# A change to a kernel

A Trainium2 kernel in Tile for eight cores. Each change is traced through the code before it is run; then its result is given, and at the end why.

## The inputs

From the reference program:

~~~python
kernel_name = 'mk_perceiver_d1_seqx_r8_d2a0ea'
~~~

The reference program's inputs, by name, type and shape, before any split over the cores:

~~~text
x: bfloat16 [128, 32, 128]
ctx_768: bfloat16 [128, 257, 96]
L0_xattn_Wq: bfloat16 [128, 1024]
L0_xattn_Wk: bfloat16 [96, 1024]
L0_xattn_Wv: bfloat16 [96, 1024]
L0_xattn_Wo: bfloat16 [1024, 128]
L0_xattn_bo: bfloat16 [128]
L0_attn_mix_k: bfloat16 [1, 1, 128]
L0_attn_mix_v: bfloat16 [1, 1, 128]
L0_attn_mix_r: bfloat16 [1, 1, 128]
L0_attn_W_key: bfloat16 [128, 128]
L0_attn_W_value: bfloat16 [128, 128]
L0_attn_W_receptance: bfloat16 [128, 128]
L0_attn_W_output: bfloat16 [128, 128]
L0_attn_time_decay: bfloat16 [16]
L0_attn_time_first: bfloat16 [16]
L0_ffn_Wr: bfloat16 [8, 128]
L0_ffn_br: bfloat16 [8]
L0_ffn_W1: bfloat16 [8, 512, 128]
L0_ffn_b1: bfloat16 [8, 512]
L0_ffn_W2: bfloat16 [8, 128, 512]
L0_ffn_b2: bfloat16 [8, 128]
~~~

## The kernel

This version passes the check below.

~~~python
from contextlib import nullcontext
from concourse import mybir
from concourse.masks import make_identity
dt = mybir.dt
F = mybir.ActivationFunctionType
A = mybir.AluOpType
AX = mybir.AxisListType
BF, FP = dt.bfloat16, dt.float32
G = 2
NB = 8
RAW = 2
SLOW = False
URG = 13
def input_shard_spec():
    ax = ("core_a", "core_b", "hbm")
    return {"x": (ax, None, None), "ctx_768": (ax, None, None)}
class K:
    pass
def load(nc, ins, cp):
    k = K()
    V, S, T, P, D = nc.vector, nc.scalar, nc.tensor, nc.gpsimd, nc.sync
    def c(shape, d, name):
        return cp.tile(shape, d, name=name)
    k.c = c
    k.x = c([128, G, 2, 128], BF, "x_in")
    k.wkT = c([128, 8, 96], BF, "wkT")
    k.wqT = c([128, 8, 128], BF, "wqT")
    k.wvT = c([128, 8, 96], BF, "wvT")
    k.ctxA = c([128, 16, 2, 128], BF, "ctxA")
    k.ctx = c([128, 16, 2, 96], BF, "ctx")
    k.cl = c([16, 96], BF, "cl")
    k.clw = c([1, RAW, 96], BF, "clw")
    k.clb = c([128, 16, 96], BF, "clb")
    k.wo = c([128, 8, 128], BF, "wo")
    k.bo_b = c([128, 128], BF, "bo_b")
    k.rwn = c([128, 4, 128], BF, "rwn")
    k.sm = c([48, 128], BF, "sm")
    k.td = c([1, 2, 16], BF, "td")
    k.wr = c([8, 129], BF, "wr")
    k.b2 = c([8, 128], BF, "b2")
    k.w1n = c([128, 32, 128], BF, "w1n")
    def ctx_load(eng, lo, hi):
        eng.dma_start(out=k.ctx[:, lo:hi].rearrange("p b j e -> p b (j e)"),
                      in_=ins["ctx_768"][lo:hi, 0:256, :].rearrange("b (p j) e -> p b (j e)", j=2))
    D.dma_start_transpose(k.wkT[:], ins["L0_xattn_Wk"][:, :])
    S.dma_start(out=k.x[:].rearrange("p a i c -> p a (i c)"),
                in_=ins["x"][:, :, :].flatten().rearrange("(a p ic) -> p a ic", a=G, p=128))
    S.dma_start(out=k.cl[:], in_=ins["ctx_768"][:, 256, :])
    D.dma_start_transpose(k.wqT[:], ins["L0_xattn_Wq"][:, :])
    for j in range(2):
        S.dma_start(out=k.ctxA[:, 0:RAW, j, 0:96],
                    in_=ins["ctx_768"][0:RAW, 0:256, :].rearrange("b (p j) e -> p b j e", j=2)[:, :, j])
    S.dma_start(out=k.clw[:], in_=ins["ctx_768"][0:RAW, 256, :].unsqueeze(0))
    D.dma_start(out=k.clb[:, RAW:], in_=ins["ctx_768"][RAW:, 256, :].partition_broadcast(128))
    ctx_load(D, RAW, 4)
    ctx_load(D, 4, 8)
    D.dma_start_transpose(k.wvT[:], ins["L0_xattn_Wv"][:, :])
    D.dma_start(out=k.wo[:], in_=ins["L0_xattn_Wo"][:, :].rearrange("(j p) c -> p j c", p=128))
    ctx_load(D, 8, 16)
    for n, w in enumerate(("W_key", "W_value", "W_receptance", "W_output")):
        D.dma_start(out=k.rwn[:, n, :], in_=ins["L0_attn_" + w][:, :])
    S.preload_act_table_set("natural_log_exp_and_others")
    return k
def load_small(nc, k, ins):
    P = nc.gpsimd
    for n, w in enumerate(("mix_k", "mix_v", "mix_r")):
        P.dma_start(out=k.sm[n:n + 1, :], in_=ins["L0_attn_" + w][0, :, :])
    P.dma_start(out=k.sm[3:35, :], in_=ins["L0_ffn_b1"][:, :].rearrange("e (c f) -> (e c) f", f=128))
    P.dma_start(out=k.td[:, 0, :], in_=ins["L0_attn_time_decay"][:].unsqueeze(0))
    P.dma_start(out=k.td[:, 1, :], in_=ins["L0_attn_time_first"][:].unsqueeze(0))
    P.dma_start(out=k.bo_b[:], in_=ins["L0_xattn_bo"][:].partition_broadcast(128))
def load_w1(nc, k, ins):
    P = nc.gpsimd
    for q in range(4):
        P.dma_start(out=k.w1n[:, 8 * q:8 * q + 8, :],
                    in_=ins["L0_ffn_W1"][2 * q:2 * q + 2, :, :].rearrange("e (c f) d -> f (e c) d", f=128))
    P.dma_start(out=k.wr[:, 0:128], in_=ins["L0_ffn_Wr"][:, :])
    P.dma_start(out=k.wr[:, 128:129], in_=ins["L0_ffn_br"][:].unsqueeze(1))
    P.dma_start(out=k.b2[:], in_=ins["L0_ffn_b2"][:, :])
def setup(nc, k, ps):
    c = k.c
    V, S, T, P, D = nc.vector, nc.scalar, nc.tensor, nc.gpsimd, nc.sync
    wz = c([128, 512], BF, "wz")
    V.memset(wz[:], 0.0)
    warm = ps.tile([128, 512], FP, name="warm", tag="psO", bufs=2)
    for _ in range(16):
        T.matmul(warm[:], lhsT=wz[:, 0:128], rhs=wz[:], start=True, stop=True)
    k.ident = c([128, 128], BF, "ident")
    make_identity(nc, k.ident[:])
    k.identf = c([128, 128], FP, "identf")
    P.tensor_copy(k.identf[:], k.ident[:])
    k.eps = c([128, 1], FP, "eps")
    V.memset(k.eps[:], 1e-5)
    V.memset(k.ctxA[:, :, :, 97:128], 0.0)
    V.memset(k.ctxA[:, :, :, 96:97], 1.0)
    k.ones = c([128, 128], BF, "ones")
    V.memset(k.ones[:], 0.0)
    V.memset(k.ones[0:1, :], 1.0)
    k.ln20 = c([128, 1], FP, "ln20")
    V.memset(k.ln20[:], -13.862943611198906)
    k.onec = c([128, 1], BF, "onec")
    V.memset(k.onec[:], 1.0)
    k.clr = c([128, RAW, 97], BF, "clr")
    V.memset(k.clr[:], 0.0)
    V.memset(k.clr[0:1, :, 96:97], 1.0)
    k.ctxT = c([128, 16, 2, 128], BF, "ctxT")
    k.M = c([128, 16, 128], BF, "M")
    V.memset(k.M[:, :, 96:128], 0.0)
    k.clT = c([128, 16], FP, "clT")
    k.clZ = c([128, 16], BF, "clZ")
    V.memset(k.clT[:], 0.0)
    V.memset(k.clZ[:], 0.0)
    k.os = [c([128, 2, 4, 128], BF, f"os{n}") for n in range(3)]
    for t in k.os:
        V.memset(t[:, :, :, 96:128], 0.0)
    k.VO = c([128, 16, 128], BF, "VO")
    V.memset(k.VO[96:128], 0.0)
    k.VOs = c([128, 128], BF, "VOs")
    V.memset(k.VOs[96:128, :], 0.0)
    k.q = [c([128, 16, 2, 128], BF, f"q{g}") for g in range(G)]
    k.OT = [c([128, NB, 512], BF, f"OT{g}") for g in range(G)]
    k.hs = [c([128, 4, 256], BF, f"hs{n}") for n in range(3)]
    k.xbo = c([128, G, 2, 128], FP, "xbo")
    k.rwT = c([128, 4, 128], BF, "rwT")
    k.woT = k.rwT[:, 3, :]
    k.w1m = c([128, 32, 128], BF, "w1m")
    k.w1T = c([128, 32, 128], BF, "w1T")
    k.w2T = c([128, 4, 1024], BF, "w2T")
    k.xn3 = [c([128, 2, 128], FP, f"xn3_{g}") for g in range(G)]
    k.x2T = [c([128, NB, 33], BF, f"x2T{g}") for g in range(G)]
    k.ekp = [c([128, NB, 33], FP, f"ekp{g}") for g in range(G)]
    k.ebp = [c([128, NB, 33], FP, f"ebp{g}") for g in range(G)]
    for g in range(G):
        for t in (k.x2T[g], k.ekp[g], k.ebp[g]):
            V.memset(t[:, :, 0:1], 0.0)
        V.memset(k.xn3[g][:, :, 0:1], 1.0)
def cl_prep(nc, k, ps):
    pc = ps.tile([96, 16], BF, name="pc", tag="mm", bufs=2)
    nc.tensor.transpose(pc[:], k.cl[:], k.ident[0:16, 0:16])
    nc.vector.tensor_copy(k.clT[0:96, :], pc[:])
    nc.vector.tensor_copy(k.clZ[0:96, RAW:], pc[:, RAW:])
def ctx_raw(nc, k, ps, lo, hi):
    for lo in range(lo, hi, 2):
        pt = ps.tile([128, 2, 2, 128], BF, name="pct", tag="mm", bufs=2)
        for b in range(2):
            for j in range(2):
                nc.tensor.transpose(pt[:, b, j, :], k.ctxA[:, lo + b, j, :], k.ident[:])
        for b in range(2):
            nc.vector.tensor_scalar(k.ctxT[:, lo + b], pt[:, b], k.clT[:, lo + b:lo + b + 1], None, A.subtract)
def ctx_sub(nc, k, lo, hi):
    nc.gpsimd.tensor_tensor(k.ctxA[:, lo:hi, :, 0:96], k.ctx[:, lo:hi],
                            k.clb[:, lo:hi].unsqueeze(2).to_broadcast([128, hi - lo, 2, 96]), A.subtract)
def ctx_tr(nc, k, lo, hi):
    nc.sync.dma_start_transpose(k.ctxT[:, lo:hi].rearrange("e b j p -> e (b j) p"),
                                k.ctxA[:, lo:hi].rearrange("p b j e -> p (b j e)"))
def fold_q(nc, k, ps):
    for t in range(2):
        pm = ps.tile([128, 2, 512], FP, name="pm", tag="S", bufs=2)
        for a in range(2):
            for q in range(4):
                h = 2 * (4 * a + q) + t
                nc.tensor.matmul(pm[:, a, 96 * q:96 * q + 96], lhsT=k.wqT[64 * t:64 * t + 64, h // 2, :],
                                 rhs=k.wkT[64 * t:64 * t + 64, h // 2, :], start=True, stop=True)
        dst = k.M[:, :, 0:96].rearrange("p (a q t) e -> p t a q e", a=2, t=2)[:, t]
        src = pm[:, :, 0:384].rearrange("p a (q e) -> p a q e", e=96)
        for a in range(2):
            if t:
                nc.scalar.activation(dst[:, a], src[:, a], F.Copy, scale=0.125)
            else:
                nc.vector.tensor_scalar(dst[:, a], src[:, a], 0.125, None, A.mult)
def fold_v(nc, k, ps):
    for j in range(4):
        pm = ps.tile([96, 4, 128], FP, name="pvo", tag="mm", bufs=2)
        for q in range(4):
            h = 2 * (4 * (j // 2) + q) + j % 2
            r0 = 64 * (h % 2)
            nc.tensor.matmul(pm[:, q, :], lhsT=k.wvT[r0:r0 + 64, h // 2, :], rhs=k.wo[r0:r0 + 64, h // 2, :],
                             start=True, stop=True)
        dst = k.VO[0:96].rearrange("p (a q t) e -> p a t q e", a=2, t=2)[:, j // 2, j % 2]
        if j == 2:
            nc.vector.tensor_copy(dst, pm[:])
        else:
            nc.scalar.activation(dst, pm[:], F.Copy)
        yield
    pm = ps.tile([96, 128], FP, name="pvs", tag="mm", bufs=2)
    for j in range(8):
        nc.tensor.matmul(pm[:], lhsT=k.wvT[:, j, :], rhs=k.wo[:, j, :], start=(j == 0), stop=(j == 7))
    nc.vector.tensor_copy(k.VOs[0:96, :], pm[:])
    yield
def prep_rwkv(nc, k, ps):
    c = k.c
    V, S, T, P, D = nc.vector, nc.scalar, nc.tensor, nc.gpsimd, nc.sync
    tdr = c([1, 2, 16, 8], BF, "tdr")
    V.tensor_copy(tdr[:], k.td[:].unsqueeze(3).to_broadcast([1, 2, 16, 8]))
    one = c([1, 1], BF, "one")
    V.memset(one[:], 1.0)
    yield
    smT = ps.tile([128, 48], BF, name="smT", tag="mm", bufs=2)
    T.transpose(smT[:, 0:35], k.sm[0:35, :], k.ident[0:35, 0:35])
    ptd = ps.tile([128, 2], FP, name="ptd", tag="psO", bufs=2)
    for n in range(2):
        T.matmul(ptd[:, n:n + 1], lhsT=tdr[:, n, :, :].rearrange("o h e -> o (h e)"), rhs=one[:],
                 start=True, stop=True)
    yield
    k.cols = c([128, 35], FP, "cols")
    V.tensor_copy(k.cols[:], smT[:, 0:35])
    k.om = c([128, 3], FP, "om")
    V.tensor_scalar(k.om[:], k.cols[:, 0:3], -1.0, 1.0, A.mult, A.add)
    k.eu = c([128, 4], FP, "eu")
    S.activation(k.eu[:, 0:2], ptd[:], F.Exp)
    S.activation(k.eu[:, 2:3], k.eu[:, 0:1], F.Exp, scale=-1.0)
    yield
    yield
    k.wc = c([128, 3], FP, "wc")
    V.tensor_scalar(k.wc[:, 0:1], k.eu[:, 2:3], 1e-7, None, A.max)
    V.tensor_tensor(k.wc[:, 1:2], k.wc[:, 0:1], k.eu[:, 1:2], A.mult)
    V.tensor_scalar(k.wc[:, 2:3], k.wc[:, 0:1], 1e-6, None, A.mult)
    dec = c([128, 33], FP, "dec")
    V.tensor_scalar(dec[:], k.tio[:], k.eu[:, 0:1], 87.3, A.mult, A.is_le)
    V.tensor_scalar(dec[:], dec[:], k.wc[:, 0:1], None, A.mult)
    V.memset(dec[:, 0:1], 0.0)
    V.memset(dec[:, 32:33], 0.0)
    k.dec1 = dec
    yield
def pool_pre(nc, k):
    c, P = k.c, nc.gpsimd
    k.tio = c([128, 33], FP, "tio")
    P.iota(k.tio[:], [[1, 33]], base=0, channel_multiplier=0, allow_small_or_imprecise_dtypes=True)
    k.blk = c([128, 128], BF, "blk")
    P.memset(k.blk[:], 1.0)
    bv = k.blk[:].rearrange("p (h e) -> p h e", e=8)
    P.affine_select(out=bv, in_=bv, pattern=[[-8, 16], [0, 8]], compare_op=A.is_ge, fill=0.0, base=0,
                    channel_multiplier=1)
    P.affine_select(out=bv, in_=bv, pattern=[[8, 16], [0, 8]], compare_op=A.is_ge, fill=0.0, base=7,
                    channel_multiplier=-1)
    k.rank = c([128, 8], FP, "rk")
    P.iota(k.rank[:], [[-1, 8]], base=8, channel_multiplier=0, allow_small_or_imprecise_dtypes=True)
def pool_rwkv(nc, k):
    c, P = k.c, nc.gpsimd
    P.tensor_tensor(k.xbo[:].rearrange("p a i c -> p (a i) c"), k.x[:].rearrange("p a i c -> p (a i) c"),
                    k.bo_b[:].unsqueeze(1).to_broadcast([128, 2 * G, 128]), A.add)
    k.wA = c([128, 3, 128], BF, "wA")
    k.wB = c([128, 3, 128], BF, "wB")
    for w, m in ((k.wA, k.cols), (k.wB, k.om)):
        P.tensor_tensor(w[:], k.rwT[:, 0:3, :], m[:, 0:3].unsqueeze(2).to_broadcast([128, 3, 128]), A.mult)
    k.dec = c([128, NB, 33], FP, "dec8")
    P.tensor_copy(k.dec[:], k.dec1[:].unsqueeze(1).to_broadcast([128, NB, 33]))
def pool_w1(nc, k):
    c, P = k.c, nc.gpsimd
    k.wrm = c([8, 128], FP, "wrm")
    for q in range(4):
        sl = slice(8 * q, 8 * q + 8)
        P.tensor_tensor(k.w1m[:, sl, 1:128], k.w1n[:, sl, 1:128],
                        k.w1n[:, sl, 0:1].to_broadcast([128, 8, 127]), A.subtract)
        P.tensor_copy(k.w1m[:, sl, 0], k.cols[:, 3 + 8 * q:11 + 8 * q])
    P.tensor_tensor(k.wrm[:], k.wr[:, 0:128], k.wr[:, 0:1].to_broadcast([8, 128]), A.subtract)
    P.tensor_copy(k.wrm[:, 0:1], k.wr[:, 128:129])
def w1_tr(nc, k, q):
    sl = slice(8 * q, 8 * q + 8)
    nc.sync.dma_start_transpose(k.w1T[:, sl, :], k.w1m[:, sl, :].rearrange("f n d -> f (n d)"))
def w2_tr(nc, k, ins, q):
    nc.sync.dma_start_transpose(k.w2T[:, :, 256 * q:256 * q + 256],
                                ins["L0_ffn_W2"][2 * q:2 * q + 2, :, :].rearrange("e d f -> (e d) f"))
def prep_router(nc, k, ps):
    pw = ps.tile([128, 8], FP, name="pw", tag="mm", bufs=2)
    nc.tensor.transpose(pw[:], k.wrm[:], k.identf[0:8, 0:8])
    k.wrh = k.c([128, 8], BF, "wrh")
    k.wrl = k.c([128, 8], BF, "wrl")
    nc.vector.tensor_copy(k.wrh[:], pw[:])
    nc.vector.tensor_tensor(k.wrl[:], pw[:], k.wrh[:], A.subtract)
def behind(tc, later, earlier):
    tc.add_manual_dep(later.ins, earlier.ins.name, mybir.DependencyInfo(
        mybir.DependencyClass.NoSync, mybir.DependencyReason.DATA), reason="order")
def ln_stats(nc, k, wp, src):
    V, S = nc.vector, nc.scalar
    st = wp.tile([128, 2, 6], FP, name="st")
    mv = wp.tile([128, 2, 2], FP, name="mv")
    for i in range(2):
        V.bn_stats(st[:, i, :], src[:, i, :])
    for i in range(2):
        V.bn_aggr(mv[:, i, :], st[:, i, :])
    rs = wp.tile([128, 2, 2], FP, name="rs")
    S.activation(rs[:, :, 0], mv[:, :, 1], F.Ln, bias=k.eps[:])
    S.activation(rs[:, :, 1], rs[:, :, 0], F.Exp, scale=-0.5)
    return mv, rs
def ln_apply(nc, src, dst, mr, c0=0):
    mv, rs = mr
    for i in range(2):
        nc.vector.tensor_scalar(dst[:, i, c0:], src[:, i, c0:], mv[:, i, 0:1], rs[:, i, 1:2], A.subtract, A.mult)
def qproj(nc, k, g, wp, ps, first):
    V, S, T, P = nc.vector, nc.scalar, nc.tensor, nc.gpsimd
    mr = ln_stats(nc, k, wp, k.x[:, g])
    yield
    yield
    xn = wp.tile([128, 2, 128], BF, name="xn")
    ln_apply(nc, k.x[:, g], xn, mr)
    yield
    pt = ps.tile([128, 2, 128], BF, name="pt", tag="mm", bufs=2)
    for i in range(2):
        T.transpose(pt[:, i, :], xn[:, i, :], k.ident[:])
    yield
    xnT = wp.tile([128, 256], BF, name="xnT")
    V.tensor_copy(xnT[:], pt[:].rearrange("p i n -> p (i n)"))
    yield
    q = k.q[g]
    if first:
        plan = ((0, 4, "S", S), (4, 2, "mm", V), (6, 4, "S", S), (10, 2, "mm", V), (12, 2, "psO", V), (14, 2, "psO", S))
    else:
        plan = [(h, 2, "mm", (S, V)[h // 2 % 2]) for h in range(0, 16, 2)]
    for h, n, tag, eng in plan:
        pq = ps.tile([128, n, 256], FP, name="pq" + tag, tag=tag, bufs=2)
        for u in range(n):
            T.matmul(pq[:, u, :], lhsT=k.M[:, h + u, :], rhs=xnT[:], start=True, stop=True)
        yield
        dst = q[:, h:h + n].rearrange("e h i p -> e h (i p)")
        if eng is S:
            S.activation(dst, pq[:], F.Copy)
        else:
            V.tensor_copy(dst, pq[:])
        yield
class Attn:
    def __init__(self, nc, k, wp, ps, slow):
        self.nc, self.k, self.wp, self.ps, self.slow = nc, k, wp, ps, slow
        self.s, self.p, self.nm = {}, {}, {}
    def S(self, b):
        nc, k, wp, ps = self.nc, self.k, self.wp, self.ps
        V, S, T = nc.vector, nc.scalar, nc.tensor
        q = k.q[b // NB]
        bl = b % NB
        cs = slice(16 * bl, 16 * bl + 16)
        sT = self.s[b] = ps.tile([128, 2, 512], FP, name="sT", tag="S", bufs=2)
        if self.slow:
            nm = wp.tile([128, 4], FP, name="nm")
            nmb = self.nm[b] = wp.tile([128, 4], BF, name="nmb")
            qb = wp.tile([128, 16, 2, 16], BF, name="qb")
            V.tensor_copy(qb[:], q[:, :, :, cs])
            qf = qb[:].rearrange("e h i p -> e (h i p)")
            for t in range(4):
                sn = ps.tile([128, 256], FP, name="sn", tag="mm", bufs=2)
                T.matmul(sn[:], lhsT=qf[:, 128 * t:128 * t + 128],
                         rhs=k.ctxT[:, b].rearrange("e j p -> e (j p)"), start=True, stop=True)
                V.tensor_reduce(nm[:, t:t + 1], sn[:], AX.X, A.max)
            V.tensor_scalar(nmb[:], nm[:], 0.0, -1.0, A.max, A.mult)
        for j in range(2):
            T.matmul(sT[:, j, :], lhsT=k.ctxT[:, b, j, :], rhs=q[:, :, :, cs], start=True, stop=not self.slow)
            if self.slow:
                for t in range(4):
                    T.matmul(sT[:, j, 128 * t:128 * t + 128], lhsT=nmb[:, t:t + 1].to_broadcast([128, 128]),
                             rhs=k.ident[:], start=False, stop=(t == 3))
    def E(self, b):
        pT = self.p[b] = self.wp.tile([128, 2, 512], BF, name="pT")
        for j in range(2):
            self.nc.scalar.activation(pT[:, j, :], self.s[b][:, j, :], F.Exp)
    def O(self, b):
        nc, k, wp, ps = self.nc, self.k, self.wp, self.ps
        V, S, T = nc.vector, nc.scalar, nc.tensor
        raw, pT = b < RAW, self.p[b]
        o = self.o = ps.tile([128, 4, 97], FP, name="o", tag="psO", bufs=2)
        if self.slow:
            nmb = self.nm[b]
            el = ps.tile([1, 4, 128], FP, name="el", tag="mm", bufs=2)
            for t in range(4):
                T.matmul(el[:, t, :], lhsT=nmb[:, t:t + 1], rhs=k.ident[:], start=True, stop=True)
            er = wp.tile([1, 4, 128], BF, name="er")
            S.activation(er[:], el[:], F.Exp)
            self.last = wp.tile([128, 4], FP, name="last")
            S.activation(self.last[:], nmb[:], F.Exp)
        if raw:
            if self.slow:
                for t in range(4):
                    T.matmul(o[:, t, :], lhsT=er[:, t, :], rhs=k.clr[0:1, b, :], start=(t == 0), stop=False,
                             skip_group_check=True)
            else:
                T.matmul(o[:], lhsT=k.ones[:], rhs=k.clr[:, b, :].unsqueeze(1).to_broadcast([128, 4, 97]),
                         start=True, stop=False, skip_group_check=True)
        elif not self.slow:
            T.matmul(o[:, :, 96], lhsT=k.ones[:], rhs=k.ones[:, 0:4], start=True, stop=False, skip_group_check=True)
        for j in range(2):
            for t in range(4):
                T.matmul(o[:, t, :], lhsT=pT[:, j, 128 * t:128 * t + 128], rhs=k.ctxA[:, b, j, 0:97],
                         start=(self.slow and not raw and t == 0 and j == 0), stop=(j == 1), skip_group_check=True)
    def N1(self, b):
        k, o = self.k, self.o
        V = self.nc.vector
        r = k.r[:, b, :]
        if self.slow and b >= RAW:
            V.tensor_tensor(r, o[:, :, 96], self.last[:], A.add)
            V.reciprocal(r, r)
        else:
            V.reciprocal(r, o[:, :, 96])
    def N2(self, b):
        k, o = self.k, self.o
        self.nc.vector.tensor_tensor(k.os[(b // 2) % 3][:, b % 2, :, 0:96], o[:, :, 0:96],
                                     k.r[:, b, :].unsqueeze(2).to_broadcast([128, 4, 96]), A.mult)
    def late(self, b):
        return b % NB >= NB - (2, 4)[b // NB]
    def Xd(self, b):
        os, bl = self.k.os[(b // 2) % 3], b % NB
        self.nc.sync.dma_start_transpose(
            self.k.OT[b // NB][:, bl - 1:bl + 1, :].rearrange("e b (t n) -> e (b t) n", t=4),
            os[:].rearrange("n b t e -> n (b t e)"))
    def Xp(self, b):
        os, bl = self.k.os[(b // 2) % 3], b % NB
        pz = self.ps.tile([128, 4, 128], BF, name="pz", tag="psO", bufs=2)
        for t in range(4):
            self.nc.tensor.transpose(pz[:, t, :], os[:, bl % 2, t, :], self.k.ident[:])
        dst = self.k.OT[b // NB][:, bl, :]
        self.nc.scalar.activation(dst, pz[:].rearrange("e t n -> e (t n)"), F.Copy)
def rwkv(nc, k, g, wp, ps, at, x1s, x2s):
    V, S, T, P = nc.vector, nc.scalar, nc.tensor, nc.gpsimd
    if g == 0:
        yT = ps.tile([128, 2, 128], FP, name="yT", tag="mm", bufs=2)
    else:
        yT2 = ps.tile([128, 2, 512], FP, name="yT", tag="S", bufs=2)
        yT = yT2[:, 0, 0:256].rearrange("c (i n) -> c i n", i=2)
    OTv = k.OT[g][:].rearrange("e b (h i p) -> e h i b p", h=16, i=2)
    yv = (yT[:] if g == 0 else yT).rearrange("c i (b p) -> c i b p", b=NB)
    cl = k.clZ[:, g * NB:g * NB + NB].unsqueeze(1).unsqueeze(3).to_broadcast([128, 2, NB, 16])
    for lo, hi in ((0, 4), (4, 8)):
        T.matmul(yv[:, :, lo:hi], lhsT=k.VOs[:], rhs=cl[:, :, lo:hi], start=(lo == 0), stop=False,
                 skip_group_check=True)
        for h in range(16):
            T.matmul(yv[:, :, lo:hi], lhsT=k.VO[:, h, :], rhs=OTv[:, h, :, lo:hi], start=False, stop=(h == 15),
                     skip_group_check=True)
            if h == 7:
                yield
        if lo == 0:
            yield
    yield
    yS = wp.tile([128, 2, 128], FP, name="yS")
    S.activation(yS[:], yT[:] if g == 0 else yT, F.Copy)
    yield
    y = ps.tile([128, 2, 128], FP, name="y", tag=("mm", "psO")[g], bufs=2)
    for i in range(2):
        T.transpose(y[:, i, :], yS[:, i, :], k.identf[:])
    yield
    x1 = wp.tile([128, 2, 128], FP, name="x1")
    x1s[g] = x1
    V.tensor_tensor(x1[:], y[:], k.xbo[:, g], A.add)
    mr = ln_stats(nc, k, wp, x1)
    yield
    yield
    xn = wp.tile([128, 2, 128], BF, name="xn2")
    ln_apply(nc, x1, xn, mr)
    yield
    pt = ps.tile([128, 2, 256], BF, name="pt2", tag="mm", bufs=2)
    for i in range(2):
        T.transpose(pt[:, i, 0:128], xn[:, i, :], k.ident[:])
    yield
    x2T, ekp, ebp = k.x2T[g], k.ekp[g], k.ebp[g]
    for i in range(2):
        V.tensor_copy(x2T[:, :, 1:33].rearrange("c b (p i) -> c b p i", i=2)[:, :, :, i],
                      pt[:, i, 0:128].rearrange("c (b p) -> c b p", p=16))
    yield
    cur, prev = x2T[:, :, 1:33], x2T[:, :, 0:32]
    kv = ps.tile([128, 2, 256], FP, name="kv", tag="mm", bufs=2)
    pr = ps.tile([128, 256], FP, name="pr", tag="mm", bufs=2)
    for n, o in ((0, kv[:, 0, :]), (1, kv[:, 1, :]), (2, pr[:])):
        T.matmul(o, lhsT=k.wA[:, n, :], rhs=cur, start=True, stop=False)
        T.matmul(o, lhsT=k.wB[:, n, :], rhs=prev, start=False, stop=True)
    yield
    ek = wp.tile([128, 256], BF, name="ek")
    S.activation(ek[:], kv[:, 0, :], F.Exp)
    rc = wp.tile([128, 256], FP, name="rc")
    S.activation(rc[:], pr[:], F.Exp, scale=-1.0)
    P.tensor_scalar(rc[:], rc[:], 1e18, None, A.min)
    num0 = wp.tile([128, 256], FP, name="num0")
    V.tensor_tensor(ekp[:, :, 1:33], kv[:, 1, :].rearrange("c (b t) -> c b t", b=NB),
                    ek[:].rearrange("c (b t) -> c b t", b=NB), A.mult)
    P.tensor_scalar(num0[:].rearrange("c (b t) -> c b t", b=NB), ekp[:, :, 1:33], k.wc[:, 1:2], None, A.mult)
    yield
    eb = ps.tile([128, 256], FP, name="eb", tag="mm", bufs=2)
    T.matmul(eb[:], lhsT=k.blk[:], rhs=ek[:], start=True, stop=True)
    yield
    za = wp.tile([128, NB, 33], FP, name="za")
    zb = wp.tile([128, NB, 33], FP, name="zb")
    fl = lambda t: t[:].rearrange("c b t -> c (b t)")
    v3 = lambda t: t[:].rearrange("c (b t) -> c b t", b=NB)
    S.activation(ebp[:, :, 1:33], eb[:].rearrange("c (b t) -> c b t", b=NB), F.Copy)
    S.activation(rc[:], rc[:], F.Ln, bias=1.0)
    V.tensor_tensor_scan(fl(za), fl(ekp), fl(k.dec), 0.0, A.add, A.mult)
    V.tensor_tensor_scan(fl(zb), fl(ebp), fl(k.dec), 0.0, A.add, A.mult)
    yield
    yield
    S.activation(rc[:], rc[:], F.Exp, scale=-1.0)
    den = wp.tile([128, 256], FP, name="den")
    num = wp.tile([128, 256], FP, name="num")
    V.scalar_tensor_tensor(v3(den), ebp[:, :, 1:33], k.wc[:, 1:2], zb[:, :, 0:32], A.mult, A.add)
    V.tensor_scalar(den[:], den[:], k.wc[:, 2:3], None, A.max)
    S.activation(den[:], den[:], F.Ln, scale=2.0 ** -20)
    S.activation(den[:], den[:], F.Exp, scale=-1.0, bias=k.ln20[:])
    yield
    P.tensor_tensor(v3(num), v3(num0), za[:, :, 0:32], A.add)
    P.tensor_tensor(num[:], num[:], rc[:], A.mult)
    yield
    yield
    rw = wp.tile([128, 2, 128], BF, name="rw")
    V.tensor_tensor(rw[:], num[:].rearrange("c (q i) -> c i q", i=2), den[:].rearrange("c (q i) -> c i q", i=2),
                    A.mult)
    yield
    po = ps.tile([128, 2, 128], FP, name="po2", tag="mm", bufs=2)
    for i in range(2):
        T.matmul(po[:, i, :], lhsT=rw[:, i, :], rhs=k.woT, start=True, stop=True)
    yield
    x2 = wp.tile([128, 2, 128], FP, name="x2")
    x2s[g] = x2
    V.tensor_tensor(x2[:], po[:], x1[:], A.add)
    yield
class Ffn:
    def __init__(self, nc, k, g, wp, ps, x2, outb, split):
        self.nc, self.k, self.g, self.wp, self.ps, self.x2, self.outb = nc, k, g, wp, ps, x2, outb
        self.split, self.hp, self.hs, self.y = split, {}, {}, {}
    def pre1(self):
        nc, k, g, wp, ps, x2 = self.nc, self.k, self.g, self.wp, self.ps, self.x2
        V, S, T = nc.vector, nc.scalar, nc.tensor
        mr = ln_stats(nc, k, wp, x2)
        yield
        ln_apply(nc, x2, k.xn3[g], mr, c0=1)
        pt = ps.tile([128, 2, 128], FP, name="pt3", tag="mm", bufs=2)
        for i in range(2):
            T.transpose(pt[:, i, :], k.xn3[g][:, i, :], k.identf[:])
        yield
        self.xb = wp.tile([128, 256], BF, name="xb")
        V.tensor_copy(self.xb[:], pt[:].rearrange("p i n -> p (i n)"))
        self.xl = wp.tile([128, 256], BF, name="xl")
        V.tensor_tensor(self.xl[:], pt[:].rearrange("p i n -> p (i n)"), self.xb[:], A.subtract)
        yield
    def pre2(self):
        nc, k, g, wp, ps = self.nc, self.k, self.g, self.wp, self.ps
        V, S, T = nc.vector, nc.scalar, nc.tensor
        pl = ps.tile([128, 2, 8], FP, name="plg", tag="mm", bufs=2)
        for i in range(2):
            ti = slice(128 * i, 128 * i + 128)
            T.matmul(pl[:, i, :], lhsT=self.xb[:, ti], rhs=k.wrh[:], start=True, stop=False)
            T.matmul(pl[:, i, :], lhsT=self.xb[:, ti], rhs=k.wrl[:], start=False, stop=False)
            T.matmul(pl[:, i, :], lhsT=self.xl[:, ti], rhs=k.wrh[:], start=False, stop=True)
        mx = wp.tile([128, 2], FP, name="mx")
        lg = wp.tile([128, 2, 8], FP, name="lg")
        V.tensor_reduce(mx[:], pl[:], AX.X, A.max)
        V.tensor_tensor(lg[:], pl[:], mx[:].unsqueeze(2).to_broadcast([128, 2, 8]), A.is_equal)
        V.tensor_tensor(lg[:], lg[:], k.rank[:].unsqueeze(1).to_broadcast([128, 2, 8]), A.mult)
        mx2 = wp.tile([128, 2], FP, name="mx2")
        V.tensor_reduce(mx2[:], lg[:], AX.X, A.max)
        self.oh = wp.tile([128, 2, 8], FP, name="oh")
        ohb = wp.tile([128, 2, 8], BF, name="ohb")
        V.tensor_tensor(self.oh[:], lg[:], mx2[:].unsqueeze(2).to_broadcast([128, 2, 8]), A.is_equal)
        V.tensor_copy(ohb[:], self.oh[:])
        yield
        poh = ps.tile([8, 256], BF, name="poh", tag="mm", bufs=2)
        for i in range(2):
            T.transpose(poh[:, 128 * i:128 * i + 128], ohb[:, i, :], k.ident[:])
        yield
        ohT = wp.tile([8, 256], BF, name="ohT")
        V.tensor_copy(ohT[:], poh[:])
        yield
        pb = ps.tile([128, 2, 128], FP, name="pb", tag="mm", bufs=2)
        for i in range(2):
            T.matmul(pb[:, i, :], lhsT=ohT[:, 128 * i:128 * i + 128], rhs=k.b2[:], start=True, stop=True)
        yield
        V.tensor_tensor(self.acc[:], pb[:], self.acc[:], A.add)
        yield
    def W1(self, e):
        k, ps = self.k, self.ps
        if self.split:
            self.hp[e] = [ps.tile([128, 2, 256], FP, name="hp" + t, tag=t, bufs=2) for t in ("S", "mm")]
            out = [self.hp[e][q // 2][:, q % 2, :] for q in range(4)]
        else:
            self.hp[e] = ps.tile([128, 4, 256], FP, name="hp", tag="S", bufs=2)
            out = [self.hp[e][:, q, :] for q in range(4)]
        for q in range(4):
            self.nc.tensor.matmul(out[q], lhsT=k.w1T[:, 4 * e + q, :], rhs=self.xb[:], start=True, stop=True)
    def R(self, e):
        hs = self.hs[e] = self.k.hs[e % 3]
        S, V = self.nc.scalar, self.nc.vector
        if self.split:
            S.activation(hs[:, 0:2], self.hp[e][0][:], F.Relu)
            if e not in (0, 7):
                S.activation(hs[:, 2:4], self.hp[e][1][:], F.Relu)
            else:
                V.tensor_scalar(hs[:, 2:4], self.hp[e][1][:], 0.0, None, A.max)
        else:
            S.activation(hs[:], self.hp[e][:], F.Relu)
    def W2(self, e):
        k, hs = self.k, self.hs[e]
        y = self.y[e] = self.ps.tile([128, 2, 128], FP, name="yf", tag="psO", bufs=2)
        for i in range(2):
            for q in range(4):
                self.lw = self.nc.tensor.matmul(y[:, i, :], lhsT=hs[:, q, 128 * i:128 * i + 128],
                                      rhs=k.w2T[:, q, 128 * e:128 * e + 128], start=(q == 0), stop=(q == 3))
    def Y(self, e):
        y = self.y[e]
        if e == 0:
            self.acc = self.wp.tile([128, 2, 128], FP, name="acc")
        acc = self.acc
        for i in range(2):
            self.nc.vector.scalar_tensor_tensor(self.outb.o(self.g, i) if e == 7 else acc[:, i, :], y[:, i, :],
                                                self.oh[:, i, e:e + 1], (acc if e else self.x2)[:, i, :],
                                                A.mult, A.add)
def adv(gens, n=1):
    while n and gens:
        try:
            next(gens[0])
            n -= 1
        except StopIteration:
            gens.pop(0)
def both(a, b):
    live = [a, b]
    while live:
        for g in list(live):
            try:
                next(g)
                yield
            except StopIteration:
                live.remove(g)
def drain(gens):
    while gens:
        adv(gens)
def mark(nc, k, wp, flag):
    V = nc.vector
    ok = wp.tile([128, 64], BF, name="ok")
    V.tensor_scalar(ok[:], k.r[:].rearrange("p b t -> p (b t)"), 1e-25, None, A.is_ge)
    V.tensor_reduce(flag, ok[:], AX.X, A.min)
def unsafe(nc, k, wp, ps, flags, bad):
    V, T = nc.vector, nc.tensor
    ok = wp.tile([128, 8], BF, name="okc")
    V.tensor_copy(ok[:], flags)
    yield
    pf = ps.tile([1, 8], FP, name="pf", tag="mm", bufs=2)
    T.matmul(pf[:], lhsT=k.onec[:], rhs=ok[:], start=True, stop=True)
    yield
    mn = wp.tile([1, 1], FP, name="mn")
    V.tensor_reduce(mn[:], pf[:], AX.X, A.min)
    V.tensor_scalar(bad[:], mn[:], 127.5, None, A.is_lt)
    yield
class Ends:
    def __init__(self, tc, cp, out):
        self.tc, self.nc = tc, tc.nc
        self.of = out[:, :, :].flatten().rearrange("(r a p ic) -> a p r ic", r=8, a=G, p=128)
        self.mine = [cp.tile([128, 258], BF, name=f"mine{g}") for g in range(G)]
        self.every = [cp.tile([128, 8, 258], BF, name=f"every{g}") for g in range(G)]
    def o(self, g, i):
        return self.mine[g][:, 128 * i:128 * i + 128]
    def send(self, g):
        src, dst = self.mine[g], self.every[g]
        with self.tc.collective(replica_groups=[list(range(8))], shared_outs=[dst[:]], sems=1) as cc:
            cc.remote_dma_broadcast_einops(dst[:], src[:], remote_sem=cc.sems[0], repeat="R p f -> S p R f")
            cc.wait_inc(cc.sems[0], 16, acquire=[dst[:]])
        self.nc.sync.dma_start(out=self.of[g], in_=dst[:, :, 0:256])
def again(nc, k, wp, ps, outb):
    at = Attn(nc, k, wp, ps, True)
    for b in range(16):
        at.S(b)
        at.E(b)
        at.O(b)
        at.N1(b)
        at.N2(b)
        at.Xp(b)
    x1, x2 = [None] * G, [None] * G
    for g in range(G):
        drain([rwkv(nc, k, g, wp, ps, at, x1, x2)])
        f = Ffn(nc, k, g, wp, ps, x2[g], outb, False)
        drain([f.pre1()])
        p2 = f.pre2()
        next(p2)
        for e in range(8):
            f.W1(e)
            f.R(e)
            f.W2(e)
            f.Y(e)
            if e == 3:
                drain([p2])
def body(tc, nc, k, ins, wp, ps, outb, slow, man):
    V, S, T, P, D = nc.vector, nc.scalar, nc.tensor, nc.gpsimd, nc.sync
    at = Attn(nc, k, wp, ps, slow)
    x1, x2 = [None] * G, [None] * G
    setup(nc, k, ps)
    load_small(nc, k, ins)
    pool_pre(nc, k)
    q0 = qproj(nc, k, 0, wp, ps, True)
    adv([q0], 5)
    fold_q(nc, k, ps)
    V.tensor_copy(k.clr[0:1, :, 0:96], k.clw[:])
    cl_prep(nc, k, ps)
    ctx_raw(nc, k, ps, 0, RAW)
    drain([q0])
    for lo, hi in ((2, 4), (4, 8), (8, 12)):
        ctx_sub(nc, k, lo, hi)
    load_w1(nc, k, ins)
    ctx_sub(nc, k, 12, 16)
    tr = D.dma_start_transpose
    sp = {0: [lambda: ctx_tr(nc, k, 8, 12)],
          1: [lambda: tr(k.rwT[:], k.rwn[:].rearrange("o n c -> o (n c)")), lambda: ctx_tr(nc, k, 12, 16)],
          2: [lambda: w2_tr(nc, k, ins, 0)], 4: [lambda: w2_tr(nc, k, ins, 1)],
          6: [lambda: w2_tr(nc, k, ins, 2)], 7: [lambda: w2_tr(nc, k, ins, 3)],
          8: [lambda: w1_tr(nc, k, 0)], 10: [lambda: w1_tr(nc, k, 1)],
          12: [lambda: w1_tr(nc, k, 2)], 13: [lambda: w1_tr(nc, k, 3)]}
    ctx_tr(nc, k, 2, 4)
    ctx_tr(nc, k, 4, 8)
    fv = fold_v(nc, k, ps)
    adv([fv], 2)
    at.S(0)
    at.E(0)
    at.S(1)
    drain([fv])
    drain([prep_rwkv(nc, k, ps)])
    man.__exit__(None, None, None)
    man = tc.manual_schedule(engines={mybir.EngineType.SP, mybir.EngineType.Pool})
    man.__enter__()
    fill = [qproj(nc, k, 1, wp, ps, False)]
    r0, r1 = rwkv(nc, k, 0, wp, ps, at, x1, x2), rwkv(nc, k, 1, wp, ps, at, x1, x2)
    for b in range(16):
        if b == 4:
            pool_rwkv(nc, k)
            pool_w1(nc, k)
        if b == 8:
            drain(fill)
            fill.append(r0)
        with tc.high_priority() if b >= URG else nullcontext():
            if b + 1 < 16:
                at.E(b + 1)
            at.O(b)
        if b == 6:
            drain(fill)
        with tc.high_priority() if b >= URG else nullcontext():
            if b + 2 < 16:
                at.S(b + 2)
            if b > 0 and at.late(b - 1):
                at.Xp(b - 1)
        adv(fill, 1)
        with tc.high_priority() if b >= URG else nullcontext():
            at.N1(b)
        adv(fill, 1)
        with tc.high_priority() if b >= URG else nullcontext():
            at.N2(b)
        if not at.late(b) and b % 2:
            at.Xd(b)
        for f in sp.get(b, []):
            f()
        adv(fill, 3 if b < 6 else 2)
    prep_router(nc, k, ps)
    with tc.high_priority():
        at.Xp(15)
    drain(fill)
    man.__exit__(None, None, None)
    fill = [r1]
    adv(fill, 10)
    f = Ffn(nc, k, 0, wp, ps, x2[0], outb, False)
    drain([f.pre1()])
    p2 = f.pre2()
    for e in range(8):
        if e == 5:
            for g in range(G):
                nc.gpsimd.memset(outb.mine[g][:, 256:258], 1.0)
            mark(nc, k, wp, outb.mine[0][:, 256:257])
        adv(fill, 4)
        f.W1(e)
        f.R(e)
        f.W2(e)
        if e == 0:
            next(p2)
        f.Y(e)
        if e == 3:
            drain([p2])
        if e == 4:
            drain(fill)
            f1 = Ffn(nc, k, 1, wp, ps, x2[1], outb, True)
            fill = [f1.pre1()]
    drain(fill)
    outb.send(0)
    f = f1
    p2 = f.pre2()
    bad = wp.tile([1, 1], dt.int32, name="bad")
    chk = [unsafe(nc, k, wp, ps, outb.every[0][:, :, 256], bad)]
    with tc.manual_schedule():
        f.W1(0)
        f.R(0)
        f.W1(1)
        next(p2)
        for e in range(8):
            f.W2(e)
            if e < 7:
                f.R(e + 1)
            f.Y(e)
            if e < 6:
                f.W1(e + 2)
            adv([p2], 1)
            if e > 2:
                adv(chk, 1)
    outb.send(1)
    with tc.If(nc.values_load(bad[0:1, 0:1], min_val=0, max_val=1) != 0):
        again(nc, k, wp, ps, outb)
        outb.send(0)
        outb.send(1)
def kernel(tc, ins, outs):
    nc = tc.nc
    out = outs[0]
    with tc.sbuf_pool(name="cst", bufs=1) as cp, tc.sbuf_pool(name="wrk", bufs=2) as wp, \
            tc.psum_pool(name="ps", bufs=1) as ps:
        outb = Ends(tc, cp, out)
        man = tc.manual_schedule()
        man.__enter__()
        k = load(nc, ins, cp)
        k.tc = tc
        k.r = cp.tile([128, 16, 4], FP, name="r_all")
        body(tc, nc, k, ins, wp, ps, outb, SLOW, man)
~~~

## The check

Each version is built for the chip and then run in the instruction-level simulator with its race detector on. The run must end, and the outputs must be finite and agree with the reference within bounds. A version can fail by a data race, a semaphore race, a deadlock, NaN or inf, wrong values, a read of memory that it has not written, or a refusal by the build. The simulator fills memory that was never written with NaN and refuses most reads of bytes that still belong to an earlier tile. Tile gives a tile its slot at its first write; tiles of one tag take their slots in the order in which the code first writes them, while other ready work may be reordered; a deadlock over slots is found when the kernel is built. The race detector takes semaphore waits and drains, with what follows from them, as order. Queue order serves between TensorE's matmuls and transposes, except in the row-tile case below; on another engine it does not order a compute instruction's write after an earlier compute instruction's read, whatever the distance. It also counts as data races, when nothing orders them, two engines on one PSUM bank and 32-partition quadrant, reads included; two matmuls from different row tiles of one tiling mode into one bank and quadrant; and two Pool instructions in which different Q7 cores both read or both write the same 16 partitions, the cores being counted from each operand's start partition. A wait on an engine's compute instruction covers its earlier compute instructions. Most reads of SBUF or PSUM bytes last written under another tensor's name are refused, padding included.

## Change 1, to the kernel above

~~~diff
--- before.py
+++ after.py
@@ -56,9 +56,7 @@
     ctx_load(D, 4, 8)
     D.dma_start_transpose(k.wvT[:], ins["L0_xattn_Wv"][:, :])
     D.dma_start(out=k.wo[:], in_=ins["L0_xattn_Wo"][:, :].rearrange("(j p) c -> p j c", p=128))
-    ctx_load(D, 8, 16)
-    for n, w in enumerate(("W_key", "W_value", "W_receptance", "W_output")):
-        D.dma_start(out=k.rwn[:, n, :], in_=ins["L0_attn_" + w][:, :])
+    k.ctx_load = ctx_load
     S.preload_act_table_set("natural_log_exp_and_others")
     return k
 def load_small(nc, k, ins):
@@ -683,8 +681,14 @@
     cl_prep(nc, k, ps)
     ctx_raw(nc, k, ps, 0, RAW)
     drain([q0])
-    for lo, hi in ((2, 4), (4, 8), (8, 12)):
-        ctx_sub(nc, k, lo, hi)
+    ctx_sub(nc, k, 2, 4)
+    ctx_sub(nc, k, 4, 8)
+    ctx_tr(nc, k, 2, 4)
+    k.ctx_load(D, 8, 16)
+    ctx_tr(nc, k, 4, 8)
+    for n, w in enumerate(("W_key", "W_value", "W_receptance", "W_output")):
+        D.dma_start(out=k.rwn[:, n, :], in_=ins["L0_attn_" + w][:, :])
+    ctx_sub(nc, k, 8, 12)
     load_w1(nc, k, ins)
     ctx_sub(nc, k, 12, 16)
     tr = D.dma_start_transpose
@@ -694,8 +698,6 @@
           6: [lambda: w2_tr(nc, k, ins, 2)], 7: [lambda: w2_tr(nc, k, ins, 3)],
           8: [lambda: w1_tr(nc, k, 0)], 10: [lambda: w1_tr(nc, k, 1)],
           12: [lambda: w1_tr(nc, k, 2)], 13: [lambda: w1_tr(nc, k, 3)]}
-    ctx_tr(nc, k, 2, 4)
-    ctx_tr(nc, k, 4, 8)
     fv = fold_v(nc, k, ps)
     adv([fv], 2)
     at.S(0)
~~~

### Trace

1. The hunks in order.
 - In `load`: `ctx_load(D, 8, 16)` and the four `rwn` loads leave the SP queue there. `k.ctx_load = ctx_load` is added. Buffers: `ctx[:, 8:16]`, `rwn`.
 - In `body` after `drain([q0])`: the loop of three `ctx_sub` calls is unrolled, and between its second and third call come `ctx_tr(2,4)`, `k.ctx_load(D, 8, 16)`, `ctx_tr(4,8)` and the `rwn` loads.
 - Before `fold_v`: the two `ctx_tr` calls are removed. No PSUM bank, pool tag, shape or index changes.

2. Names first. `ctx_load` is a closure over `k` and `ins` of `load`, with parameters `(eng, lo, hi)`. It is set on the instance `k`, so no `self` is bound, and `k.ctx_load(D, 8, 16)` passes eng=D, lo=8, hi=16. `body` has `D = nc.sync` and receives `ins`. `load` runs before `body`. Every name resolves.

3. Operands. Destination `ctx[:, 8:16]` viewed as `p b (j e)` is [128, 8, 192]; the source rows 0:256 split as `(p j)` give p=128, then 192 contiguous elements. It is the same DMA from the same engine, bf16 to bf16, so nothing is cast. The `rwn` loads are also textually the same.

4. SP order now: wkT, wqT, clb, ctx 2:4, ctx 4:8, wvT, wo, `ctx_tr(2,4)`, ctx 8:16, `ctx_tr(4,8)`, four rwn, then in the main loop `ctx_tr(8,12)` at b=0, `at.Xd(1)`, `rwT` and `ctx_tr(12,16)` at b=1. Pool order: loads of `load_small`, `pool_pre`, sub 2:4, sub 4:8, sub 8:12, four w1 loads with the wr, br and b2 loads, sub 12:16.

5. Can SP and Pool wait on each other for ever, given that the schedule is manual and SP follows code order? `ctx_tr(2,4)` waits for sub 2:4. That waits for `ctx[:, 2:4]` and `clb[:, 2:]`, both earlier on SP, and for Vector's memsets of `ctxA`, in `setup`. `ctx_load(8,16)` sits behind that transpose, and sub 8:12 on Pool waits for it; but the transpose needs only sub 2:4, which Pool issues two instructions before sub 8:12. `ctx_tr(4,8)` needs sub 4:8, also before sub 8:12. Every edge points back in code order, so there is no cycle.

6. Could Vector or TensorE be held by something SP now delays, and Pool by them in turn? Before `ctx_tr(2,4)`, Vector needs x (ACT queue), wkT, wqT (SP, first), clw, cl and `ctxA[:, 0:RAW]` (ACT). `fold_v` needs wvT and wo, both still in front of the transposes. Sub 2:4 needs Vector only for the `setup` memsets. No engine that feeds sub 2:4 waits for a moved DMA.

7. Is sub 8:12 able to read `ctx[:, 8:12]` before it is written? The load now stands at `k.ctx_load(D, 8, 16)`, and `ctx_sub(nc, k, 8, 12)` follows it in the code, so the dependency is recorded as write then read and a wait is emitted. Sub 12:16 follows as well. Had the load been traced after the subtraction, the read would be of unwritten bytes; the text order rules that out.

8. `rwn`: its sole reader is `tr(k.rwT[:], k.rwn[:]...)` at b=1, long after the loads. All four n are written, 4×128 columns on 128 partitions.

9. `ctx_tr(2,4)` reads `ctxA[:, 2:4]`, all 128 columns: 0:96 by sub, 96 and 97:128 by the Vector memsets in `setup`. It writes `ctxT[:, 2:4]`; `ctx_raw(0, RAW)` wrote only `ctxT[:, 0:2]`. First reader is `at.S(2)` in trip b=0, after both transposes. `ctxT[:, 4:8]` is first read by `at.S(4)` at b=2. Later sub 8:12 writes `ctxA[:, 8:12]`, disjoint from the transposes' reads of 2:8.

10. Does a transpose mixed with plain loads corrupt anything? The Trainium skill's DMA page says two transposing streams must be serialised but a transpose next to ordinary DMAs needs nothing. All transposes here are issued from SP, one stream. Remote broadcasts come only at `outb.send`, far later, unchanged.

11. Completion order: the same page says that DMAs of one queue are not ordered among themselves. No moved DMA relies on that: ctx 8:16 and rwn go to fresh bytes, and their readers wait for completion semaphores that Tile generates.

12. Slots: `ctx`, `rwn`, `ctxT` have own names in a bufs=1 pool, with no shared tag, so a later first write of `rwn` moves no other tile's slot. Space is unchanged.

13. Weighing: no fault found. The riskiest access is Pool's read of `ctx[:, 8:12]` behind a load queued after a transpose that needs Pool; it closes because `ctx_sub(nc, k, 2, 4)` and `ctx_sub(nc, k, 4, 8)` precede it on Pool and `k.ctx_load(D, 8, 16)` precedes it in the code. The forecast is a pass.

Verdict before the run: it passes the check (chance of passing: 95 in 100).

### Result

The version passed the check.

## Why change 1 passed

A near version read memory that it had not written, or went out of bounds:

~~~text
concourse.bass_interp.WorkerFailure: Worker process crashed during simulation: 1 (exit code 1), 2 (exit code 1), 3 (exit code 1), 4 (exit code 1), 5 (exit code 1), 6 (exit code 1), 7 (exit code 1), 8 (exit code 1)
Worker 1 raised RuntimeError: Attempt to read data for sbuf tensor ctx_114 (id: 15) accessed memory that's uninitialized
(The other workers' errors are in this exception's `raised`, and on stderr.)
~~~

From that version to this one:

~~~diff
--- before.py
+++ after.py
@@ -682,6 +682,12 @@
     ctx_raw(nc, k, ps, 0, RAW)
     drain([q0])
-    for lo, hi in ((2, 4), (4, 8), (8, 12)):
-        ctx_sub(nc, k, lo, hi)
+    ctx_sub(nc, k, 2, 4)
+    ctx_sub(nc, k, 4, 8)
+    ctx_tr(nc, k, 2, 4)
+    k.ctx_load(D, 8, 16)
+    ctx_tr(nc, k, 4, 8)
+    for n, w in enumerate(("W_key", "W_value", "W_receptance", "W_output")):
+        D.dma_start(out=k.rwn[:, n, :], in_=ins["L0_attn_" + w][:, :])
+    ctx_sub(nc, k, 8, 12)
     load_w1(nc, k, ins)
     ctx_sub(nc, k, 12, 16)
@@ -693,9 +699,4 @@
           8: [lambda: w1_tr(nc, k, 0)], 10: [lambda: w1_tr(nc, k, 1)],
           12: [lambda: w1_tr(nc, k, 2)], 13: [lambda: w1_tr(nc, k, 3)]}
-    ctx_tr(nc, k, 2, 4)
-    k.ctx_load(D, 8, 16)
-    ctx_tr(nc, k, 4, 8)
-    for n, w in enumerate(("W_key", "W_value", "W_receptance", "W_output")):
-        D.dma_start(out=k.rwn[:, n, :], in_=ins["L0_attn_" + w][:, :])
     fv = fold_v(nc, k, ps)
     adv([fv], 2)
~~~

The easiest break is Pool's read of `k.ctx[:, 8:12]`. Its load has left `load` and is now issued on SP in `body`, behind `ctx_tr(nc, k, 2, 4)`, which itself waits for Pool. Two things keep it right.

- `k.ctx_load(D, 8, 16)` is traced before `ctx_sub(nc, k, 8, 12)` and `ctx_sub(nc, k, 12, 16)`. Tile therefore records write then read and makes Pool wait for the load.
- `ctx_sub(nc, k, 2, 4)` comes earlier on Pool than `ctx_sub(nc, k, 8, 12)`. The one moved transpose ahead of the load, `ctx_tr(nc, k, 2, 4)`, therefore never waits for a Pool that waits for the load; `ctx_tr(nc, k, 4, 8)` stands behind the load.

In the near version the loop still ran `ctx_sub` over (8, 12), and `ctx_sub(nc, k, 12, 16)` followed, while `k.ctx_load(D, 8, 16)` stood further down, before `fold_v`. The subtractions were traced with no earlier writer of `ctx[:, 8:16]`. The message names tensor `ctx_114` as uninitialized; the reading instruction is not named and is likely the (8, 12) subtraction. The rule, that dependencies follow the order of the code, comes from the language's dependency tracking, and the message agrees.

On a chip. No chip run of this version is shown, and a pass in the simulator leaves that open.

The trace in hindsight. The forecast was right. Step 7 decided it: it named the load before the subtraction and stated that the reverse order would read unwritten bytes, which is the near version's fault. Step 5 closed the possible cycle between SP and Pool, and the pass settles that for the build and the simulator. Recounted: [128, 8, 192] for the load, 4×128 columns of `rwn`, first reads of `ctxT` at `at.S(2)` in trip 0 and `at.S(4)` in trip 2, all correct. Steps 5 and 6 make sub 2:4 wait for the `ctxA` memsets of `setup`, but it writes columns 0:96 and they write 96:128, so by bytes it is `ctx_tr(nc, k, 2, 4)` that needs them; the absence of a cycle is not affected. Step 4's Pool order leaves out Pool's work in `setup`, the `k.identf` copy included, which comes before the loads of `load_small` and changes nothing. Step 7's emitted wait rests on Tile's tracking, not on a printed line.

To carry over. When a load is moved later in a Tile kernel, check that it still precedes every reader in the code's order, and that nothing ahead of it on its queue waits for a reader that waits for this load.
